# Four chained attention layers with range-checked softmax and a general fallback

A Trainium2 kernel in Tile, and a series of changes to it. Each change is traced through the code, then its result is given.

For each image the kernel runs four attention layers on N = 4096 tokens of C = 64 channels, held as two stacked halves of 64 partitions. `fast_path` takes softmax exponentials without subtracting a maximum, lets `in_range` record whether every reciprocal sum stayed within bounds, and `general_path` runs under `tc.If(n_bad > 0)` otherwise. In each layer TensorE writes scores into the two-slot pool `ps_s`, ScalarE turns them into `p` tiles in SBUF, and TensorE sums values into banks of the four-slot pool `ps_a`. VectorE adds the partial softmax sums and normalises, and GpSimd does the range test. `pipeline` issues `first` for two trips, then `then` for trips `lag` behind, and the framework derives the semaphore waits from tile accesses and slot reuse.

## The inputs

The reference program's inputs, by name, type and shape:

~~~text
x: float32 [4, 64, 64, 64]
L0_conv_Wq: float32 [64, 64]
L0_conv_bq: float32 [64]
L0_conv_Wk: float32 [64, 64]
L0_conv_bk: float32 [64]
L0_conv_Wv: float32 [64, 64]
L0_conv_bv: float32 [64]
L0_conv_gamma: float32 [1]
L1_conv_w_theta: float32 [64, 8]
L1_conv_w_phi: float32 [64, 8]
L1_conv_w_g: float32 [64, 32]
L1_conv_w_o: float32 [32, 64]
L1_conv_b_o: float32 [64]
L1_conv_u_theta: float32 [8]
L1_conv_u_phi: float32 [8]
L1_conv_u_g: float32 [32]
L1_conv_u_o: float32 [64]
L1_conv_sigma: float32 []
L2_conv_gn_w: float32 [64]
L2_conv_gn_b: float32 [64]
L2_conv_Wq: float32 [64, 64]
L2_conv_bq: float32 [64]
L2_conv_Wk: float32 [64, 64]
L2_conv_bk: float32 [64]
L2_conv_Wv: float32 [64, 64]
L2_conv_bv: float32 [64]
L2_conv_Wp: float32 [64, 64]
L2_conv_bp: float32 [64]
L3_conv_gamma: float32 [64]
L3_conv_beta: float32 [64]
L3_conv_wq: float32 [64, 64]
L3_conv_bq: float32 [64]
L3_conv_wk: float32 [64, 64]
L3_conv_bk: float32 [64]
L3_conv_wv: float32 [64, 64]
L3_conv_bv: float32 [64]
L3_conv_wp: float32 [64, 64]
L3_conv_bp: float32 [64]
~~~

## The kernel

This version passes the check below. Parts that the changes do not touch are left out, as marked.

~~~python
from contextlib import ExitStack
import concourse.bass as bass
import concourse.tile as tile
from concourse import mybir
from concourse.bass import ds
from concourse.masks import make_identity
FP = mybir.dt.float32
I32 = mybir.dt.int32
AF = mybir.ActivationFunctionType
ALU = mybir.AluOpType
AX = mybir.AxisListType
PSUM = bass.MemoryType.PSUM
SUM_MIN, SUM_MAX = 1e-25, 1e30
def general_path(tc: tile.TileContext, a: dict, out: bass.AP):
    ctx = ExitStack()
    with ctx:
        nc = tc.nc
        x = a["x"]
        B, H, W, C = x.shape
        N = H * W
        P = 128
        NB = N // P
        CH = 1024
        NCH = N // CH
        const = ctx.enter_context(tc.tile_pool(name="const", bufs=1))
        small = ctx.enter_context(tc.tile_pool(name="small", bufs=4))
        xin_p = ctx.enter_context(tc.tile_pool(name="xin", bufs=2))
        xa_p = ctx.enter_context(tc.tile_pool(name="xa", bufs=2))
        qk_p = ctx.enter_context(tc.tile_pool(name="qk", bufs=1))
        v_p = ctx.enter_context(tc.tile_pool(name="v", bufs=2))
        p_p = ctx.enter_context(tc.tile_pool(name="p", bufs=9))
        pt_p = ctx.enter_context(tc.tile_pool(name="pt", bufs=3))
        o_p = ctx.enter_context(tc.tile_pool(name="o", bufs=2))
        ps_s = ctx.enter_context(tc.tile_pool(name="ps_s", bufs=2, space=PSUM))
        ps_t = ctx.enter_context(tc.tile_pool(name="ps_t", bufs=2, space=PSUM))
        ps_o = ctx.enter_context(tc.tile_pool(name="ps_o", bufs=2, space=PSUM))
        def s_tile():
            return ps_s.tile([P, CH], FP, tag="s", name="s")
        def t_tile():
            return ps_t.tile([P, 512], FP, tag="t", name="t")
        def o_tile():
            return ps_o.tile([P, 512], FP, tag="o", name="o")
        def load_x(b):
            t = xin_p.tile([P, NB, C], FP, tag="xin", name="xin")
            half = NB // 2
            src = x[b].rearrange("h w c -> (h w) c").rearrange("(t p) c -> p t c", p=P)
            nc.sync.dma_start(t[:, :half, :], src[:, :half, :])
            nc.sync.dma_start(t[:, half:, :], src[:, half:, :])
            return t
        xin = load_x(0)
        def ctile(shape, name):
            return const.tile(shape, FP, tag=name, name=name)
        def column(dst, src):
            nc.scalar.dma_start(dst, src.rearrange("(c o) -> c o", o=1))
        def rows(dst, src):
            nc.scalar.dma_start(dst, src.partition_broadcast(dst.shape[0]))
        ident = ctile([P, P], "ident")
        make_identity(nc, ident)
        ones = ctile([C, C], "ones")
        nc.gpsimd.memset(ones, 1.0)
        avg2 = ctile([C, C], "avg2")
        nc.gpsimd.memset(avg2, 1.0 / (2 * N))
        avg3 = ctile([C, 8, C // 8], "avg3")
        nc.gpsimd.memset(avg3, 1.0 / (C // 8 * N))
        for base, mult in ((0, 1), (C // 8 - 1, -1)):
            nc.gpsimd.affine_select(
                out=avg3, in_=avg3, compare_op=ALU.is_ge, fill=0.0, base=base,
                pattern=[[-mult * (C // 8), 8], [0, C // 8]], channel_multiplier=mult,
            )
        avg3 = avg3.rearrange("p g j -> p (g j)")
        def twice(name, src):
            t = ctile([C, 2, C], name)
            for i in range(2):
                nc.scalar.dma_start(t[:, i, :], src)
            return t.rearrange("p i f -> p (i f)")
        def column_twice(name, src):
            t = ctile([P, 1], name)
            for i in range(2):
                column(t[i * C : (i + 1) * C, :], src)
            return t
# ... lines 81 to 132 left out
            def col(name):
                return ctile([r, 1], f"{name}_{n}")
            def inverse_norm(dst, squares):
                nc.scalar.activation(dst, squares, AF.Sqrt)
                nc.vector.tensor_scalar(dst, dst, 1e-12, None, ALU.add)
                nc.vector.reciprocal(dst, dst)
# ... lines 139 to 171 left out
        def scores(dst, q, blk, k, c, kk, step):
            for i in range(2):
                r = slice(i * step, i * step + kk)
                nc.tensor.matmul(
                    dst[:, ds(i * 512, 512)],
                    q[r, ds(blk * P, P)],
                    k[r, ds(c * CH + i * 512, 512)],
                    start=True, stop=True,
                )
        def project(dst, w, rhs, m, evacuate):
            for c in range(NCH):
                s = s_tile()
                for i in range(2):
                    nc.tensor.matmul(
                        s[:m, ds(i * 512, 512)], w, rhs[:, ds(c * CH + i * 512, 512)],
                        start=True, stop=True,
                    )
                evacuate(c, dst, s)
        def biased(bias):
            def evacuate(c, dst, s):
                if c % 2 == 0:
                    nc.vector.tensor_scalar(dst[:, ds(c * CH, CH)], s, bias, None, ALU.add)
                else:
                    nc.scalar.activation(dst[:, ds(c * CH, CH)], s, AF.Identity, bias=bias)
            return evacuate
        def values(v, w, bias, rhs):
            for g in range(NB // 8):
                t = t_tile().rearrange("p (i f) -> p i f", f=C)
                for i in range(8):
                    nc.tensor.matmul(t[:, i, :], rhs[:, ds((g * 8 + i) * P, P)], w, start=True, stop=True)
                nc.vector.tensor_tensor(
                    v[:, g * 8 : g * 8 + 8, 0:C], t, bias.unsqueeze(1).to_broadcast([P, 8, C]), ALU.add
                )
        def attention(q, k, v, kk, step, nch, d, group, finish):
# ... lines 206 to 209 left out
            def stage_s(u):
                blk, c = divmod(u, nch)
                if c == 0:
                    nms[blk] = small.tile([P, nch], FP, tag=f"nm{nch}", name="nm")
                s = s_tile()
                scores(s, q, blk, k, c, kk, step)
                return s
            def stage_exp(u, s):
                blk, c = divmod(u, nch)
                nm = nms[blk]
                nc.vector.tensor_reduce(nm[:, c : c + 1], s, AX.X, ALU.max, negate=True)
                p = p_p.tile([P, CH], FP, tag="p", name="p")
                nc.scalar.activation(p, s, AF.Exp, bias=nm[:, c : c + 1])
                return p
            def stage_t(u, p):
                pt = pt_p.tile([P, 8, P], FP, tag="pt", name="pt")
                for h in range(2):
                    t = t_tile().rearrange("p (i f) -> p i f", f=P)
                    for i in range(4):
                        nc.tensor.transpose(t[:, i, :], p[:, ds((4 * h + i) * P, P)], ident)
                    if h == 0:
                        nc.vector.tensor_copy(pt[:, 0:4, :], t)
                    else:
                        nc.scalar.copy(pt[:, 4:8, :], t)
                return pt
# ... lines 235 to 248 left out
            def combine(blk, o):
# ... lines 250 to 252 left out
                if i == 0:
                    on[g] = o_p.tile([P, group, d], FP, tag=f"on{d}", name="on")
                if nch == 1:
                    total = o[:, 0, :]
                else:
                    least = small.tile([P, 1], FP, tag="least", name="least")
                    nc.vector.tensor_reduce(least, nm, AX.X, ALU.min)
                    wgt = small.tile([P, nch], FP, tag="wgt", name="wgt")
                    nc.scalar.activation(wgt, nm, AF.Exp, bias=least, scale=-1.0)
                    ow = small.tile([P, nch, d], FP, tag="ow", name="ow")
# ... lines 263 to 265 left out
                    total = small.tile([P, d], FP, tag="total", name="total")
                    nc.vector.tensor_reduce(total, ow.rearrange("p c f -> p f c"), AX.X, ALU.add)
                rz = small.tile([P, 1], FP, tag="rz", name="rz")
# ... lines 269 to 282 left out
        def transposed(o, d, name):
            t = t_tile()
            for i in range(4):
                nc.tensor.transpose(t[:d, ds(i * P, P)], o[:, i, :], ident)
            oT = o_p.tile([d, 512], FP, tag=name, name=name)
            nc.scalar.copy(oT, t[:d, :])
            return oT
        def big(name):
            return qk_p.tile([P, N], FP, tag=name, name=name)
        def xa(name):
            return xa_p.tile([C, N], FP, tag="xa", name=name)
        def layer0(xin):
# ... lines 295 to 303 left out
            v = v_p.tile([P, NB, C + 1], FP, tag="v", name="v0")
            values(v, wv0, bv0, xT)
            acc = [o_tile(), o_tile(), t_tile(), t_tile()]
            LAG = 6
            ps, vs, nms, zs = {}, {}, {}, {}
            for u in range(NB * NCH + LAG):
                if u < NB * NCH:
                    i, c = divmod(u, NCH)
                    if c == 0:
                        nms[i] = small.tile([P, NCH], FP, tag="nm0", name="nm0")
                        zs[i] = small.tile([P, NCH], FP, tag="z0", name="z0")
# ... lines 315 to 318 left out
                    p = ps[u] = p_p.tile([P, CH], FP, tag="p", name="p")
                    nc.scalar.activation(p, s, AF.Exp, bias=nm[:, c : c + 1], accum_out=z[:, c : c + 1])
                    if c == NCH - 1:
                        least = small.tile([P, 1], FP, tag="least", name="least")
                        nc.vector.tensor_reduce(least, nm, AX.X, ALU.min)
                        wgt = small.tile([P, NCH], FP, tag="wgt", name="wgt")
                        nc.scalar.activation(wgt, nm, AF.Exp, bias=least, scale=-1.0)
                        nc.vector.tensor_tensor(z, z, wgt, ALU.mult)
                        rz = small.tile([P, 1], FP, tag="rz", name="rz")
# ... lines 328 to 330 left out
                        vs[i] = o_p.tile([P, NCH, C], FP, tag="vs", name="vs")
# ... lines 332 to 354 left out
        def layer1(x1):
            q, k = big("q"), big("k")
            def plain(c, dst, s):
                (nc.vector.tensor_copy if c % 2 else nc.scalar.copy)(dst[:64, ds(c * CH, CH)], s[:64, :])
            def pooled(c, dst, s):
                nc.vector.tensor_reduce(
                    dst[:96, ds(c * (CH // 4), CH // 4)].rearrange("p (a b) -> p a b", b=W // 2),
                    s[:96, :].rearrange("p (a i b j) -> p a b i j", i=2, b=W // 2, j=2),
                    AX.XY, ALU.max,
                )
            project(q, wth1, x1, 64, plain)
            project(k, wpg1, x1, 96, pooled)
            M = N // 4
            g = v_p.tile([P, M // P, D2 + 1], FP, tag="g", name="g1")
# ... lines 369 to 374 left out
            def finish(i, o):
                oT = transposed(o, D2 + 1, "oT1")
                cols = ds(i * 512, 512)
                t = t_tile()
                nc.tensor.matmul(t[:C, :], wo1, oT, start=True, stop=True)
                nc.vector.scalar_tensor_tensor(
                    x2[:, cols], t[:C, :], sigma1, x1[:, cols], ALU.mult, ALU.add
                )
            attention(q, k, g, D8, 32, 1, D2 + 1, 4, finish)
            return x2
        def inverse_deviation(dst, var, eps):
            nc.vector.tensor_scalar(dst, var, eps, None, ALU.add)
            nc.scalar.activation(dst, dst, AF.Sqrt)
            nc.vector.reciprocal(dst, dst)
        def layer2(x2):
            G = C // 2
            xc, sq = big("q"), big("k")
            grouped = lambda ap: ap.rearrange("p (g r) -> p g r", g=G)
            stat = small.tile([C, G], FP, tag="stat2", name="stat2")
            mean = small.tile([C, G], FP, tag="mean2", name="mean2")
# ... lines 395 to 398 left out
            nc.vector.tensor_tensor(
                grouped(xc[:C, :]), grouped(x2),
                mean.unsqueeze(2).to_broadcast([C, G, N // G]), ALU.subtract,
            )
            nc.scalar.activation(sq[:C, :], xc[:C, :], AF.Square)
            stat = small.tile([C, G], FP, tag="stat2", name="stat2")
# ... lines 405 to 407 left out
            rstd = small.tile([C, G], FP, tag="rstd2", name="rstd2")
            inverse_deviation(rstd, t[:C, :G], 1e-5)
            fac = small.tile([C, C], FP, tag="fac2", name="fac2")
            nc.vector.tensor_tensor(
                fac.rearrange("p (g j) -> p g j", j=2), gw2.rearrange("p (g j) -> p g j", j=2),
                rstd.unsqueeze(2).to_broadcast([C, G, 2]), ALU.mult,
            )
            xn = xa("xn2").rearrange("p (h c) -> p h c", c=H)
            xnc = xn.rearrange("p h c -> p c h")
            nc.vector.tensor_tensor(
                xnc, xc[:C, :].rearrange("p (c h) -> p c h", h=W),
                fac.unsqueeze(2).to_broadcast([C, H, W]), ALU.mult,
            )
            nc.vector.tensor_tensor(xn, xn, gb2.unsqueeze(1).to_broadcast([C, W, H]), ALU.add)
            q, k = big("q"), big("k")
            v = v_p.tile([P, NB, H + 1], FP, tag="v", name="v2")
            nc.gpsimd.memset(v[:, :, H : H + 1], 1.0)
            for g in range(W // 4):
                t = t_tile().rearrange("p (h i f) -> p h i f", h=4, i=2)
# ... lines 427 to 432 left out
                for i, dst in enumerate((q, k)):
                    nc.vector.tensor_tensor(
                        dst[:, ds(g * 4 * C, 4 * C)].rearrange("p (h f) -> p h f", f=C), t[:, :, i, :],
                        bqk2[:, i, :].unsqueeze(1).to_broadcast([P, 4, C]), ALU.add,
                    )
            xe = xn.rearrange("p (t r) c -> p r t c", r=2)
            for g in range(NB // 8):
                t = t_tile()
                for r in range(2):
# ... lines 442 to 450 left out
            def finish(g, o):
                for r in range(2):
                    t = t_tile()
                    rr = slice(r * C, (r + 1) * C)
                    nc.tensor.matmul(t[:C, :], wp2[rr, :], o[rr, :, 0:H], start=True, stop=True)
                    nc.vector.scalar_tensor_tensor(
                        x3v[:, r, 8 * g : 8 * g + 8, :], t[:C, :].rearrange("p (t c) -> p t c", c=H), bp2,
                        x2v[:, r, 8 * g : 8 * g + 8, :], ALU.add, ALU.add,
                    )
            attention(q, k, v, H, H, NCH, H + 1, 8, finish)
            return x3
        def layer3(x3, dst):
            h, sq = xa("h3"), big("k")
            stat = small.tile([C, 1], FP, tag="stat3", name="stat3")
# ... lines 465 to 467 left out
            mean = small.tile([C, 1], FP, tag="mean3", name="mean3")
            nc.vector.tensor_copy(mean, t[:C, 0:1])
            nc.vector.tensor_scalar(h, x3, mean, None, ALU.subtract)
            stat = small.tile([C, 1], FP, tag="stat3", name="stat3")
# ... lines 472 to 474 left out
            fac = small.tile([C, 1], FP, tag="fac3", name="fac3")
# ... lines 476 to 481 left out
            v = v_p.tile([P, NB, C + 1], FP, tag="v", name="v3")
            nc.gpsimd.memset(v[:, :, C : C + 1], 1.0)
            values(v, wv3, bv3, h)
            def finish(g, o):
                oT = transposed(o, C + 1, "oT3")
                t = t_tile().rearrange("p (i f) -> p i f", f=C)
                for i in range(4):
                    nc.tensor.matmul(t[:, i, :], oT[:, ds(i * P, P)], wp3, start=True, stop=False)
                    nc.tensor.matmul(
                        t[:, i, :], h[:, ds((g * 4 + i) * P, P)], ident[:C, :C], start=False, stop=True
                    )
                y = o_p.tile([P, 4, C], FP, tag="y", name="y")
                nc.vector.tensor_copy(y, t[:, 0:4, :])
                nc.sync.dma_start(dst[:, g * 4 : g * 4 + 4, :], y)
# ... lines 496 to 498 left out
        for b in range(B):
            here = xin
            if b + 1 < B:
                xin = load_x(b + 1)
            dst = out[b].rearrange("h w c -> (h w) c").rearrange("(t p) c -> p t c", p=P)
            layer3(layer2(layer1(layer0(here))), dst)
def fast_path(tc: tile.TileContext, a: dict, out: bass.AP, bad):
    nc = tc.nc
    x = a["x"]
    B, H, W, C = x.shape
    N = H * W
    P = 128
    W2 = W // 2
    S = N // 2
    NC = S // 512
    NB = N // P
    D8, D2 = C // 8, C // 2
    ctx = ExitStack()
    pool = lambda name, bufs, **kw: ctx.enter_context(tc.tile_pool(name=name, bufs=bufs, **kw))
    const, small = pool("const", 1), pool("small", 4)
    xin_p, xa_p, qk_p, v_p = pool("xin", 2), pool("xa", 3), pool("qk", 1), pool("v", 2)
    p_p, z_p, o_p = pool("p", 10), pool("z", 2), pool("o", 2)
    ps_s, ps_a = pool("ps_s", 2, space=PSUM), pool("ps_a", 4, space=PSUM)
    def s_tile():
        return ps_s.tile([P, 1024], FP, tag="s", name="s")
    def a_tile(name):
        return ps_a.tile([P, 512], FP, tag="a", name=name)
    def tokens(ap):
        return ap.rearrange("(k r) (i w) c -> r w k i c", r=4, i=2)
    def load_x(b):
        t = xin_p.tile([P, NB // 2, 2, C], FP, tag="xin", name="xin")
        src = tokens(x[b])
        for r in range(4):
            for i in range(2):
                nc.sync.dma_start(t[r * W2 : (r + 1) * W2, :, i, :], src[r, :, :, i, :])
        return t
    def ctile(shape, name):
        return const.tile(shape, FP, tag=name, name=name)
    load = nc.scalar.dma_start
    def column(name, src, reps=2):
        t = ctile([P, 1], name)
        n = P // reps
        for i in range(reps):
            load(t[i * n : (i + 1) * n, :], src.rearrange("(c o) -> c o", o=1))
        return t
    def rows(dst, src):
        load(dst, src.partition_broadcast(dst.shape[0]))
    def diagonal(name, src):
        t = ctile([P, P], name)
        nc.gpsimd.memset(t, 0.0)
        for i in range(2):
            load(t[i * C : (i + 1) * C, i * C : (i + 1) * C], src)
        return t
    def fourfold(name, src):
        t = ctile([P, P], name)
        for i in range(2):
            for j in range(2):
                load(t[i * C : (i + 1) * C, j * C : (j + 1) * C], src)
        return t
# ... lines 558 to 560 left out
    ones = ctile([P, P], "ones")
    nc.gpsimd.memset(ones, 1.0)
    ok = ctile([P, 512], "ok")
    nc.gpsimd.memset(ok, 1.0)
    wq0, wk0, wv0 = fourfold("wq0", a["L0_conv_Wq"]), diagonal("wk0", a["L0_conv_Wk"]), diagonal("wv0", a["L0_conv_Wv"])
    bq0, bk0 = column("bq0", a["L0_conv_bq"]), column("bk0", a["L0_conv_bk"])
# ... lines 567 to 570 left out
    avg2 = ctile([P, P], "avg2")
    nc.gpsimd.memset(avg2, 1.0 / (2 * N))
    avg16 = ctile([P, 16, D8], "avg16")
    nc.gpsimd.memset(avg16, 1.0 / (D8 * N))
    for base, mult in ((0, 1), (D8 - 1, -1)):
        nc.gpsimd.affine_select(
            out=avg16, in_=avg16, compare_op=ALU.is_ge, fill=0.0, base=base,
            pattern=[[-mult * D8, 16], [0, D8]], channel_multiplier=mult,
        )
    avg3 = ctile([P, 2, 8, D8], "avg3")
    for i in range(2):
        nc.gpsimd.tensor_tensor(avg3[:, i, :, :], avg16[:, 0:8, :], avg16[:, 8:16, :], ALU.add)
    avg3 = avg3.rearrange("p i g j -> p (i g j)")
    sigma1 = ctile([P, 1], "sigma1")
# ... lines 585 to 604 left out
    for i, n in enumerate(("Wq", "Wk", "Wv", "Wp")):
        for j in range(2):
            load(wl2[:, i, j, :], a["L2_conv_" + n])
    wt = a_tile("wt").rearrange("p (i f) -> p i f", f=C)
    for i in range(4):
        nc.tensor.transpose(wt[:, i, :], wl2[:, i, :, :].rearrange("p j f -> p (j f)"), ident[:C, :C])
# ... lines 611 to 615 left out
    def spectral(n, dsts, factor=None):
# ... lines 617 to 622 left out
        def col(name):
            return ctile([P, 1], f"{name}_{n}")
        def inverse_norm(dst, squares):
            nc.scalar.activation(dst, squares, AF.Sqrt)
            nc.vector.tensor_scalar(dst, dst, 1e-12, None, ALU.add)
            nc.vector.reciprocal(dst, dst)
# ... lines 629 to 631 left out
        nc.vector.tensor_tensor(sq, t, t, ALU.mult)
        pt = a_tile("pt")
        nc.tensor.matmul(pt[:, 0:1], ones[:r, :], sq[:r, :], start=True, stop=True)
        inverse_norm(rn, pt[:, 0:1])
        nc.vector.tensor_tensor(t, t, rn, ALU.mult)
        vb = ctile([P, P], "vb_" + n)
        nc.vector.tensor_scalar(vb, ones, t, None, ALU.mult)
        pt = a_tile("pt")
        nc.tensor.matmul(pt[:, :d], vb[:r, :], w[:r, :], start=True, stop=True)
        s = ctile([P, d], "s_" + n)
# ... lines 642 to 655 left out
    for t in (wth1, wpg1, *wo1):
        nc.gpsimd.memset(t, 0.0)
    every = slice(0, P)
    half = lambda i: slice(i * C, (i + 1) * C)
    quarter = lambda q: slice(q * 32, q * 32 + 32)
    spectral("theta", [(wth1[half(q % 2), q * 32 : q * 32 + D8], half(q % 2), slice(0, D8)) for q in range(4)])
    spectral("phi", [(wpg1[:, q * 32 : q * 32 + D8], every, slice(0, D8)) for q in range(4)])
    spectral("g", [(wpg1[:, q * 32 + D8 : q * 32 + 2 * D8], every, slice(q * D8, q * D8 + D8)) for q in range(4)])
    spectral(
        "o",
        [(wo1[q // 2][quarter(q), half(q % 2)], quarter(q), slice(0, C)) for q in range(4)],
        factor=sigma1,
    )
    def evacuate(i, dst, src, bias=None):
        if i % 2:
            if bias is None:
                nc.vector.tensor_copy(dst, src)
            else:
                nc.vector.tensor_scalar(dst, src, bias, None, ALU.add)
        elif bias is None:
            nc.scalar.copy(dst, src)
        else:
            nc.scalar.activation(dst, src, AF.Identity, bias=bias)
    def chunk(c):
        return ds(c * 512, 512)
    def project_stacked(dst, w, rhs, bias, odd):
        for j in range(NC // 2):
            s = s_tile()
            for i in range(2):
                nc.tensor.matmul(s[:, chunk(i)], w, rhs[:, chunk(2 * j + i)], start=True, stop=True)
            evacuate(j + odd, dst[:, ds(j * 1024, 1024)], s, bias)
    def project_twice(dst, w, rhs, bias, odd):
        for c in range(NC):
            s = s_tile()
            for i in range(2):
                nc.tensor.matmul(s[:, chunk(i)], w[half(i), :], rhs[half(i), chunk(c)], start=True, stop=True)
            evacuate(c + odd, dst[:, :, chunk(c)], s.rearrange("p (i f) -> p i f", i=2), bias)
    def values(v, w, rhs, bias):
        for g in range(2):
            s = s_tile()
            for k in range(8):
                nc.tensor.matmul(s[:, ds(k * P, P)], rhs[:, ds((g * 8 + k) * P, P)], w, start=True, stop=True)
            nc.vector.tensor_tensor(
                v[:, g * 16 : g * 16 + 16, :], s.rearrange("p (k f) -> p k f", f=C),
                bias.unsqueeze(1).to_broadcast([P, 16, C]), ALU.add,
            )
    def in_range(r, width):
        o, t = ok[:, 0:width], o_p.tile([P, 512], FP, tag="holds", name="holds")[:, 0:width]
        for bound, holds in ((1.0 / SUM_MAX, ALU.is_ge), (1.0 / SUM_MIN, ALU.is_le)):
            nc.gpsimd.tensor_scalar(t, r, bound, None, holds)
            nc.gpsimd.tensor_tensor(o, o, t, ALU.mult)
    def xa(name):
        return xa_p.tile([P, S], FP, tag="xa", name=name)
    def twofold(name):
        return qk_p.tile([P, 2, S], FP, tag=name, name=name)
    def pipeline(n, lag, first, then, hooks):
        for u in range(0, n + lag, 2):
            for i in (u, u + 1):
                if i < n:
                    first(i)
            for i in (u - lag, u - lag + 1):
                if 0 <= i < n:
                    then(i)
                    for f in hooks.pop(i, ()):
                        f()
        for u in sorted(hooks):
            for f in hooks[u]:
                f()
    def layer0(xin):
        xT = xa("x0")
        for g in range(NC):
            t = a_tile("t")
            for i in range(4):
                nc.tensor.transpose(t[:, ds(i * P, P)], xin[:, g * 4 + i, :, :].rearrange("p i c -> p (i c)"), ident)
            evacuate(g, xT[:, chunk(g)], t)
        q, k = twofold("q"), qk_p.tile([P, S], FP, tag="ks", name="k")
        project_twice(q, wq0, xT, bq0, 0)
        project_stacked(k, wk0, xT, bk0, 0)
        v = v_p.tile([P, NB, C], FP, tag="v", name="v")
        values(v, wv0, xT, bv0)
        acc = [a_tile("acc") for _ in range(NC)]
        rz = z_p.tile([P, NB], FP, tag="rz", name="rz")
        ps, vs, zs = {}, {}, {}
        def first(u):
            m, c = divmod(u, NC)
            if c == 0:
                zs[m] = small.tile([P, NC], FP, tag="z0", name="z0")
            s = s_tile()
            for i in range(2):
                nc.tensor.matmul(
                    s[:, chunk(i)], q[half(i), m % 2, ds(m // 2 * P, P)], k[half(i), chunk(c)],
                    start=True, stop=True,
                )
            p = ps[u] = p_p.tile([P, 1024], FP, tag="p", name="p")
            nc.scalar.activation(p, s, AF.Exp, accum_out=zs[m][:, c : c + 1])
            if c == NC - 1:
                z = small.tile([P, 1], FP, tag="zsum", name="zsum")
                nc.vector.tensor_reduce(z, zs.pop(m), AX.X, ALU.add)
                nc.vector.reciprocal(rz[:, m : m + 1], z)
                vs[m] = o_p.tile([P, C], FP, tag="vs", name="vs")
                nc.vector.tensor_scalar(vs[m], v[:, m, :], rz[:, m : m + 1], None, ALU.mult)
        def then(u):
            m, c = divmod(u, NC)
            p = ps.pop(u)
            for i in range(2):
                nc.tensor.matmul(
                    acc[c][half(i), :], vs[m], p[:, chunk(i)], start=(m == 0), stop=(m == NB - 1)
                )
        pipeline(NB * NC, 6, first, then, {})
        in_range(rz, NB)
        x1 = xa("x1")
        for c in range(NC):
            nc.vector.scalar_tensor_tensor(x1[:, chunk(c)], acc[c], gamma0, xT[:, chunk(c)], ALU.mult, ALU.add)
        return x1
    def layer1(x1):
        th = qk_p.tile([P, S], FP, tag="ks", name="th")
        project_stacked(th, wth1, x1, None, 0)
        M = N // 4
        pg = qk_p.tile([P, M], FP, tag="pg", name="pg")
        for c in range(NC):
            s = s_tile()
            for i in range(2):
                nc.tensor.matmul(s[:, chunk(i)], wpg1[half(i), :], x1[half(i), chunk(c)], start=True, stop=True)
            nc.vector.tensor_reduce(
                pg[:, ds(c * 256, 256)].rearrange("p (a b) -> p a b", b=16),
                s.rearrange("p (a i b j) -> p a b i j", i=2, b=16, j=2), AX.XY, ALU.max,
            )
        g = v_p.tile([P, M // P, 4, D8], FP, tag="g", name="g")
        s = s_tile()
        for k in range(M // P):
            nc.tensor.transpose(s[:, ds(k * P, P)], pg[:, ds(k * P, P)], ident)
        nc.vector.tensor_copy(g, s.rearrange("p (k q f) -> p k q f", q=4, f=32)[:, :, :, D8 : 2 * D8])
        x2 = xa("x2")
        NK = M // P
        ps, accs, zaccs = {}, {}, {}
        def first(u):
            j, k = divmod(u // 2, NK)
            e = u % 2
            s = s_tile()
            for i in range(2):
                r = slice((2 * e + i) * 32, (2 * e + i) * 32 + D8)
                nc.tensor.matmul(s[:, chunk(i)], pg[r, ds(k * P, P)], th[r, chunk(2 * j + e)], start=True, stop=True)
            p = ps[u] = p_p.tile([P, 1024], FP, tag="p", name="p")
            nc.scalar.activation(p, s, AF.Exp)
            if k == 0:
                if e == 0:
                    zaccs[j] = z_p.tile([P, 2, 1024], FP, tag="zacc", name="zacc")
                nc.vector.tensor_copy(zaccs[j][:, e, :], p)
            else:
                nc.vector.tensor_tensor(zaccs[j][:, e, :], zaccs[j][:, e, :], p, ALU.add)
        def then(u):
            j, k = divmod(u // 2, NK)
            e = u % 2
            if k == 0 and e == 0:
                accs[j] = a_tile("acc")
            p = ps.pop(u)
            for i in range(2):
                nc.tensor.matmul(
                    accs[j][quarter(2 * e + i), :], g[:, k, :, :].rearrange("p q f -> p (q f)"), p[:, chunk(i)],
                    start=(k == 0), stop=(k == NK - 1),
                )
        def finish(j):
            z = a_tile("zt")
            for q in range(4):
                nc.tensor.matmul(
                    z[quarter(q), :], ones[:, 0:32], zaccs[j][:, q // 2, chunk(q % 2)], start=True, stop=True
                )
            r = o_p.tile([P, 512], FP, tag="r", name="r")
            nc.vector.reciprocal(r, z)
            in_range(r, 512)
            o = o_p.tile([P, 512], FP, tag="o", name="o")
            nc.vector.tensor_tensor(o, accs.pop(j), r, ALU.mult)
            for e in range(2):
                t = a_tile("t")
                nc.tensor.matmul(t, wo1[e], o, start=True, stop=True)
                c = chunk(2 * j + e)
                nc.vector.scalar_tensor_tensor(x2[:, c], t, bo1, x1[:, c], ALU.add, ALU.add)
        pipeline(4 * NK, 2, first, then, {2 * NK - 1 + 4: [lambda: finish(0)], 4 * NK: [lambda: finish(1)]})
        return x2
    def attention(q, k, v, finish):
        ps, accs, zaccs = {}, {}, {}
        def first(u):
            c, j = divmod(u, NB)
            s = s_tile()
            for i in range(2):
                for e in range(2):
                    nc.tensor.matmul(
                        s[half(e), chunk(i)], k[half(i), j % 2, ds(j // 2 * P + e * C, C)], q(i, c),
                        start=True, stop=True,
                    )
            p = ps[u] = p_p.tile([P, 1024], FP, tag="p", name="p")
            nc.scalar.activation(p, s, AF.Exp)
            if j == 0:
                zaccs[c] = z_p.tile([P, 1024], FP, tag="zacc", name="zacc")
                nc.vector.tensor_copy(zaccs[c], p)
            else:
                nc.vector.tensor_tensor(zaccs[c], zaccs[c], p, ALU.add)
        def then(u):
            c, j = divmod(u, NB)
            if j == 0:
                accs[c] = [a_tile("acc") for _ in range(2)]
            p = ps.pop(u)
            for e in range(2):
                for i in range(2):
                    nc.tensor.matmul(
                        accs[c][e][half(i), :], v[half(e), j, :], p[half(e), chunk(i)],
                        start=(j == 0), stop=(j == NB - 1),
                    )
        def normalise(c):
            z = s_tile()[:, 0:512]
            for i in range(2):
                nc.tensor.matmul(z[half(i), :], ones[:, 0:C], zaccs[c][:, chunk(i)], start=True, stop=True)
            r = o_p.tile([P, 512], FP, tag="r", name="r")
            nc.vector.reciprocal(r, z)
            in_range(r, 512)
            o = o_p.tile([P, 512], FP, tag="o", name="o")
            acc = accs.pop(c)
            nc.scalar.copy(o, acc[0])
            nc.vector.tensor_tensor(o, o, acc[1], ALU.add)
            nc.vector.tensor_tensor(o, o, r, ALU.mult)
            hold[c] = o
        hold = {}
        hooks = {}
        for c in range(NC):
            end = c * NB + NB - 1
            hooks.setdefault(end + 2, []).append(lambda c=c: normalise(c))
            for d, f in enumerate(finish):
                hooks.setdefault(end + 4 + 2 * d, []).append(lambda c=c, f=f: f(c, hold))
        pipeline(NC * NB, 2, first, then, hooks)
    def inverse_deviation(dst, var, eps):
        nc.vector.tensor_scalar(dst, var, eps, None, ALU.add)
        nc.scalar.activation(dst, dst, AF.Sqrt)
        nc.vector.reciprocal(dst, dst)
    def layer2(x2):
        G = H // 2
        xc, sq = xa("xc"), qk_p.tile([P, S], FP, tag="ks", name="sq")
        grouped = lambda ap: ap.rearrange("p (g r) -> p g r", g=G)
        small_tile = lambda name: small.tile([P, G], FP, tag=name, name=name)
        stat, mean = small_tile("stat2"), small_tile("mean2")
        nc.vector.tensor_reduce(stat, grouped(x2), AX.X, ALU.add)
        t = a_tile("t")
        nc.tensor.matmul(t[:, 0:G], avg2, stat, start=True, stop=True)
        nc.vector.tensor_copy(mean, t[:, 0:G])
        nc.vector.tensor_tensor(
            grouped(xc), grouped(x2), mean.unsqueeze(2).to_broadcast([P, G, S // G]), ALU.subtract
        )
        nc.scalar.activation(sq, xc, AF.Square)
        stat = small_tile("stat2")
        nc.vector.tensor_reduce(stat, grouped(sq), AX.X, ALU.add)
        t = a_tile("t")
        nc.tensor.matmul(t[:, 0:G], avg2, stat, start=True, stop=True)
        rstd = small_tile("rstd2")
        inverse_deviation(rstd, t[:, 0:G], 1e-5)
        fac = small.tile([P, G, 2], FP, tag="fac2", name="fac2")
        nc.vector.tensor_tensor(
            fac, gw2.rearrange("p (g j) -> p g j", j=2), rstd.unsqueeze(2).to_broadcast([P, G, 2]), ALU.mult
        )
        xn = xa("xn").rearrange("p (w h) -> p w h", h=H)
        nc.vector.tensor_tensor(
            xn.rearrange("p w h -> p h w"), xc.rearrange("p (h w) -> p h w", w=W2),
            fac.rearrange("p g j -> p (g j)").unsqueeze(2).to_broadcast([P, H, W2]), ALU.mult,
        )
        nc.vector.tensor_tensor(xn, xn, gb2.unsqueeze(1).to_broadcast([P, W2, H]), ALU.add)
        q, k = twofold("q"), twofold("k")
        for g in range(W2 // 4):
            s = s_tile().rearrange("p (i w j f) -> p i w j f", i=2, w=4, j=2)
            for w in range(4):
                for i in range(2):
                    for d in range(2):
                        nc.tensor.matmul(
                            s[half(d), i, w, :, :].rearrange("p j f -> p (j f)"),
                            xn[half(i), 4 * g + w, :], wqk2[half(i), :], start=True, stop=True,
                        )
            for j, (dst, bias) in enumerate(((q, bq2), (k, bk2))):
                for i in range(2):
                    nc.vector.tensor_tensor(
                        dst[:, i, ds(g * 256, 256)].rearrange("p (w f) -> p w f", f=C), s[:, i, :, j, :],
                        bias.unsqueeze(1).to_broadcast([P, 4, C]), ALU.add,
                    )
        v = v_p.tile([P, NB // 2, 2, H], FP, tag="v", name="v")
        xe = xn.rearrange("p (t e) h -> p e t h", e=2)
        for g in range(2):
            s = s_tile()
            for i in range(2):
                for e in range(2):
                    nc.tensor.matmul(
                        s[half(e), chunk(i)], wv2[half(i), :], xe[half(i), e, 8 * g : 8 * g + 8, :],
                        start=True, stop=True,
                    )
# ... lines 945 to 951 left out
        def turn(c, hold):
            o = hold.pop(c)
            t = a_tile("t")
            for i in range(4):
                nc.tensor.transpose(t[:, ds(i * P, P)], o[:, ds(i * P, P)], ident)
            hold[c] = oT = o_p.tile([P, 4, 2, H], FP, tag="oT", name="oT")
            nc.scalar.copy(oT, t.rearrange("p (t i h) -> p t i h", t=4, i=2))
        def last(c, hold):
            oT = hold.pop(c)
            for e in range(2):
                t = a_tile("t")
                for i in range(2):
                    nc.tensor.matmul(t[half(i), 0:256], wp2[half(e), :], oT[half(e), :, i, :], start=True, stop=True)
                nc.vector.scalar_tensor_tensor(
                    x3v[:, e, 4 * c : 4 * c + 4, :], t[:, 0:256].rearrange("p (t h) -> p t h", h=H), bp2,
                    x2v[:, e, 4 * c : 4 * c + 4, :], ALU.add, ALU.add,
                )
        attention(
            lambda i, c: q[half(i), i, chunk(c)], k, v.rearrange("p t i h -> p (t i) h"), [turn, last]
        )
        return x3
    def layer3(x3, dst):
        h, sq = xa("h3"), qk_p.tile([P, S], FP, tag="ks", name="sq")
        col = lambda name: small.tile([P, 1], FP, tag=name, name=name)
        stat, mean = col("stat3"), col("mean3")
        nc.vector.tensor_reduce(stat, x3, AX.X, ALU.add)
        t = a_tile("t")
        nc.tensor.matmul(t[:, 0:1], avg3, stat, start=True, stop=True)
        nc.vector.tensor_copy(mean, t[:, 0:1])
        nc.vector.tensor_scalar(h, x3, mean, None, ALU.subtract)
        stat = col("stat3")
        nc.scalar.activation(sq, h, AF.Square, accum_out=stat)
        t = a_tile("t")
        nc.tensor.matmul(t[:, 0:1], avg3, stat, start=True, stop=True)
        fac = col("fac3")
# ... lines 987 to 989 left out
        q, k = qk_p.tile([P, S], FP, tag="ks", name="q"), twofold("k")
        project_stacked(q, wq3, h, bq3, 0)
        project_twice(k, wk3, h, bk3, 0)
        v = v_p.tile([P, NB, C], FP, tag="v", name="v")
        values(v, wv3, h, bv3)
        def project(c, hold):
            o = hold.pop(c)
            t = a_tile("t")
            nc.tensor.matmul(t, wp3, o, start=True, stop=True)
            hold[c] = y = o_p.tile([P, 512], FP, tag="y", name="y")
            nc.vector.scalar_tensor_tensor(y, t, bp3, h[:, chunk(c)], ALU.add, ALU.add)
        def store(c, hold):
            y = hold.pop(c)
            t = a_tile("t")
            for i in range(4):
                nc.tensor.transpose(t[:, ds(i * P, P)], y[:, ds(i * P, P)], ident)
            yT = o_p.tile([P, 4, 2, C], FP, tag="yT", name="yT")
            nc.scalar.copy(yT, t.rearrange("p (k i c) -> p k i c", k=4, i=2))
            for r in range(4):
                for i in range(2):
                    nc.sync.dma_start(
                        dst[r, :, 4 * c : 4 * c + 4, i, :], yT[r * W2 : (r + 1) * W2, :, i, :]
                    )
# ... lines 1013 to 1018 left out
    least = small.tile([P, 1], FP, tag="least", name="least")
# ... lines 1020 to 1025 left out
def conv_seq_kernel(tc: tile.TileContext, a: dict, out: bass.AP):
    nc = tc.nc
    with tc.tile_pool(name="flag", bufs=1) as flag:
        bad = flag.tile([1, 1], I32, name="bad")
        fast_path(tc, a, out, bad)
        n_bad = nc.values_load(bad[0:1, 0:1], min_val=0, max_val=128, skip_runtime_bounds_check_because="it is a count of 128 partitions")
        with tc.If(n_bad > 0):
            general_path(tc, a, out)
_INS = [
# ... lines 1035 to 1042 left out
def kernel(**inputs):
# ... lines 1044 to 1050 left out
    for name in _INS:
# ... lines 1052 to 1055 left out
        args[name] = nc.dram_tensor(
# ... lines 1057 to 1059 left out
    out = nc.dram_tensor("out_0_dram", shape, FP, kind="ExternalOutput").ap()
# ... lines 1061 to 1065 left out
~~~

## The check

Each version is built for the chip and then run in the instruction-level simulator with its race detector on. The run must end, and the outputs must be finite and agree with the reference within bounds. A version can fail by a data race (a PSUM bank conflict among them), a semaphore race, a deadlock, NaN or inf, wrong values, a read of memory that it has not written, or a refusal by the build. The simulator fills memory that was never written with NaN and refuses most reads of bytes that still belong to an earlier tile. Tile gives a tile its slot at its first write; tiles of one tag take their slots in the order in which the code first writes them, while other ready work may be reordered; a deadlock over slots is found when the kernel is built.

## Change 1, to the kernel above

~~~diff
--- before.py
+++ after.py
@@ -742,10 +742,11 @@
                 zs[m] = small.tile([P, NC], FP, tag="z0", name="z0")
             s = s_tile()
             for i in range(2):
-                nc.tensor.matmul(
-                    s[:, chunk(i)], q[half(i), m % 2, ds(m // 2 * P, P)], k[half(i), chunk(c)],
-                    start=True, stop=True,
-                )
+                for e in range(2):
+                    nc.tensor.matmul(
+                        s[half(e), chunk(i)], q[half(i), m % 2, ds(m // 2 * P + e * C, C)], k[half(i), chunk(c)],
+                        start=True, stop=True,
+                    )
             p = ps[u] = p_p.tile([P, 1024], FP, tag="p", name="p")
             nc.scalar.activation(p, s, AF.Exp, accum_out=zs[m][:, c : c + 1])
             if c == NC - 1:
@@ -838,11 +839,9 @@
             c, j = divmod(u, NB)
             s = s_tile()
             for i in range(2):
-                for e in range(2):
-                    nc.tensor.matmul(
-                        s[half(e), chunk(i)], k[half(i), j % 2, ds(j // 2 * P + e * C, C)], q(i, c),
-                        start=True, stop=True,
-                    )
+                nc.tensor.matmul(
+                    s[:, chunk(i)], k[half(i), j % 2, ds(j // 2 * P, P)], q(i, c), start=True, stop=True
+                )
             p = ps[u] = p_p.tile([P, 1024], FP, tag="p", name="p")
             nc.scalar.activation(p, s, AF.Exp)
             if j == 0:
~~~

In `layer0`, `first` now forms each score chunk with two matmuls of C stationary columns, one per partition half of `s`, while `attention` replaces such a pair by one matmul of P columns. Two things are to be checked: whether each `start=True` matmul in `layer0` leaves the other half of its bank of `s` intact, and whether the merged matmul in `attention` puts every key on the partition that `then` expects.

`s` is [P, 1024] fp32, so `chunk(0)` and `chunk(1)` are one 2 KiB bank each. In `first`, `e = 0` writes partitions 0-63 of a bank and `e = 1` partitions 64-127 of it, each with `start=True, stop=True`. The Trainium skill's PSUM page says that such a matmul clears only written-bits, never data, and only over the 32-partition quadrants it writes. Quadrants 0-1 and 2-3 therefore leave each other intact. The two values of `i` read different row halves and write different banks. Stationary column `m // 2 * P + e * C + f` lands on partition `e * C + f`, where one matmul of P columns put it.

In `attention`, column `j // 2 * P + t` of `k` lands on partition t, for t from 0 to 127. The replaced pair sent column `e * C + f` of the same block to partition `e * C + f`, the same row. `then` multiplies `v[half(e), j, :]` with `p[half(e), chunk(i)]`, so every key still meets its own value, and each value of `i` keeps a bank of `s` to itself.

Verdict: it passes the check.

Result: the version passed the check.

## Change 2, on top of change 1

~~~diff
--- before.py
+++ after.py
@@ -1,4 +1,5 @@
 from contextlib import ExitStack
+from itertools import zip_longest
 import concourse.bass as bass
 import concourse.tile as tile
 from concourse import mybir
@@ -517,7 +518,7 @@
     pool = lambda name, bufs, **kw: ctx.enter_context(tc.tile_pool(name=name, bufs=bufs, **kw))
     const, small = pool("const", 1), pool("small", 4)
     xin_p, xa_p, qk_p, v_p = pool("xin", 2), pool("xa", 3), pool("qk", 1), pool("v", 2)
-    p_p, z_p, o_p = pool("p", 10), pool("z", 2), pool("o", 2)
+    p_p, z_p, o_p, vs_p = pool("p", 10), pool("z", 2), pool("o", 2), pool("vs", 4)
     ps_s, ps_a = pool("ps_s", 2, space=PSUM), pool("ps_a", 4, space=PSUM)
     def s_tile():
         return ps_s.tile([P, 1024], FP, tag="s", name="s")
@@ -753,16 +754,27 @@
                 z = small.tile([P, 1], FP, tag="zsum", name="zsum")
                 nc.vector.tensor_reduce(z, zs.pop(m), AX.X, ALU.add)
                 nc.vector.reciprocal(rz[:, m : m + 1], z)
-                vs[m] = o_p.tile([P, C], FP, tag="vs", name="vs")
+                vs[m] = vs_p.tile([P, C], FP, tag="vs", name="vs")
                 nc.vector.tensor_scalar(vs[m], v[:, m, :], rz[:, m : m + 1], None, ALU.mult)
-        def then(u):
-            m, c = divmod(u, NC)
-            p = ps.pop(u)
-            for i in range(2):
-                nc.tensor.matmul(
-                    acc[c][half(i), :], vs[m], p[:, chunk(i)], start=(m == 0), stop=(m == NB - 1)
-                )
-        pipeline(NB * NC, 6, first, then, {})
+        def add(t, e):
+            m = 2 * t // NC
+            for c in (2 * t % NC, 2 * t % NC + 1):
+                p = ps[2 * t + c % 2]
+                for i in range(2):
+                    nc.tensor.matmul(
+                        acc[c][half(i), :], vs[m][half(e), :], p[half(e), chunk(i)],
+                        start=(m == 0 and e == 0), stop=(m == NB - 1 and e == 1),
+                    )
+                    yield
+        pairs = NB * NC // 2
+        for t in range(pairs + 4):
+            if t < pairs:
+                first(2 * t)
+                first(2 * t + 1)
+            lower = add(t - 3, 0) if 0 <= t - 3 < pairs else ()
+            upper = add(t - 4, 1) if 0 <= t - 4 < pairs else ()
+            for _ in zip_longest(lower, upper):
+                pass
         in_range(rz, NB)
         x1 = xa("x1")
         for c in range(NC):
@@ -839,9 +851,11 @@
             c, j = divmod(u, NB)
             s = s_tile()
             for i in range(2):
-                nc.tensor.matmul(
-                    s[:, chunk(i)], k[half(i), j % 2, ds(j // 2 * P, P)], q(i, c), start=True, stop=True
-                )
+                for e in range(2):
+                    nc.tensor.matmul(
+                        s[half(e), chunk(i)], k[half(i), j % 2, ds(j // 2 * P + e * C, C)], q(i, c),
+                        start=True, stop=True,
+                    )
             p = ps[u] = p_p.tile([P, 1024], FP, tag="p", name="p")
             nc.scalar.activation(p, s, AF.Exp)
             if j == 0:
~~~

The value sums of `layer0` are split by row half into interleaved `add` generators three and four pairs behind, `vs` moves to `vs_p`, and `attention` scores return to two column halves. Two things are to be checked: whether the ten `p` slots cover every tile still awaiting its upper half, and whether interleaved matmuls of different row halves never meet in one bank of `acc`.

`first` writes `p` for u = 2t and 2t + 1 in iteration t; the upper half is read in iteration t + 4. When `p[2t + 1]` is written, tiles 2t - 8 to 2t + 1 are in use, ten for ten slots. `p[2t]` takes the slot of `p[2t - 10]`, last read in iteration t - 1, so the slots suffice.

Within one iteration the lower and upper generators serve neighbouring pairs, one on `acc` banks 0 and 1, the other on 2 and 3. In the next iteration they swap. Iteration 3 writes `acc[0][half(0), :]` from rows 0-63 of `vs[0]`; iteration 4 writes it from rows 64-127, with the same `vs[0]` and `p[0]`, so no new wait arises.

PE's newest proof of its own completion comes through `s`: u = 9 waits for the `Exp` of u = 7, hence for scores issued before the lower matmul. The Trainium skill's PSUM page leaves such row-tile writes to one bank for software to synchronize. Twelve matmuls, four of them on the earlier write's array tile, stand between this pair, but the check requires an ordering wait: a data race.

Verdict: it fails with a data race.

Result: the version failed with a data race.

~~~text
PsumBankConflict: PSUM bank conflict (core 0): PE WRITE(acc_459) and the earlier PE WRITE(acc_459) both use PSUM bank 7, partitions 0-31, and nothing orders them: the earlier instruction is PE instruction #89 and engine PE is only synchronized with PE instructions through #88. PSUM collision: two Tensor Engine matmuls from different row tiles (stationary operands at SBUF partitions 0 and 64, tiling mode 64x64) write the same PSUM bank quadrant (partitions 0-63 and 0-63) without ordering. The PE array runs different row tiles of one tiling mode concurrently; on trn2 this is NRT error 1004 (PSUM_COLLISION) at 4 or more fp32 columns per matmul and silently wrong sums at 1-2 columns. Order the two with a semaphore wait, or put them on different banks. (neuron-cc's scheduler fences such pairs, in a pass concourse does not run; Tile serializes the accesses to each PSUM bank.)
[cut]
~~~

## Change 3, on top of change 1

~~~diff
--- before.py
+++ after.py
@@ -518,6 +518,7 @@
     const, small = pool("const", 1), pool("small", 4)
     xin_p, xa_p, qk_p, v_p = pool("xin", 2), pool("xa", 3), pool("qk", 1), pool("v", 2)
     p_p, z_p, o_p = pool("p", 10), pool("z", 2), pool("o", 2)
+    vs_p, vu_p = pool("vs", 4), pool("vu", 1)
     ps_s, ps_a = pool("ps_s", 2, space=PSUM), pool("ps_a", 4, space=PSUM)
     def s_tile():
         return ps_s.tile([P, 1024], FP, tag="s", name="s")
@@ -753,16 +754,36 @@
                 z = small.tile([P, 1], FP, tag="zsum", name="zsum")
                 nc.vector.tensor_reduce(z, zs.pop(m), AX.X, ALU.add)
                 nc.vector.reciprocal(rz[:, m : m + 1], z)
-                vs[m] = o_p.tile([P, C], FP, tag="vs", name="vs")
-                nc.vector.tensor_scalar(vs[m], v[:, m, :], rz[:, m : m + 1], None, ALU.mult)
-        def then(u):
-            m, c = divmod(u, NC)
-            p = ps.pop(u)
-            for i in range(2):
-                nc.tensor.matmul(
-                    acc[c][half(i), :], vs[m], p[:, chunk(i)], start=(m == 0), stop=(m == NB - 1)
+        pairs = NB * NC // 2
+        def scale(t, e, dst):
+            if 0 <= t < pairs:
+                m = 2 * t // NC
+                nc.gpsimd.tensor_tensor(
+                    dst[half(e), :], v[half(e), m, :], rz[half(e), m : m + 1].to_broadcast([C, C]), ALU.mult
                 )
-        pipeline(NB * NC, 6, first, then, {})
+        def add(t, e, vs):
+            if 0 <= t < pairs:
+                m = 2 * t // NC
+                for c in (2 * t % NC, 2 * t % NC + 1):
+                    p = ps[2 * t + c % 2]
+                    for i in range(2):
+                        nc.tensor.matmul(
+                            acc[c][half(i), :], vs[half(e), :], p[half(e), chunk(i)],
+                            start=(m == 0 and e == 0), stop=(m == NB - 1 and e == 1),
+                        )
+                        yield
+        for t in range(pairs + 4):
+            if t >= 3:
+                vs = vs_p.tile([P, C], FP, tag="vs", name="vs")
+                scale(t - 3, 0, vs)
+                scale(t - 4, 1, vs)
+            if t < pairs:
+                first(2 * t)
+                first(2 * t + 1)
+            if t >= 3:
+                lower, upper = add(t - 3, 0, vs), add(t - 4, 1, vs)
+                for row_tile in (lower, upper) * 4:
+                    next(row_tile, None)
         in_range(rz, NB)
         x1 = xa("x1")
         for c in range(NC):
@@ -839,9 +860,11 @@
             c, j = divmod(u, NB)
             s = s_tile()
             for i in range(2):
-                nc.tensor.matmul(
-                    s[:, chunk(i)], k[half(i), j % 2, ds(j // 2 * P, P)], q(i, c), start=True, stop=True
-                )
+                for e in range(2):
+                    nc.tensor.matmul(
+                        s[half(e), chunk(i)], k[half(i), j % 2, ds(j // 2 * P + e * C, C)], q(i, c),
+                        start=True, stop=True,
+                    )
             p = ps[u] = p_p.tile([P, 1024], FP, tag="p", name="p")
             nc.scalar.activation(p, s, AF.Exp)
             if j == 0:
~~~

In `layer0`, GpSimd now scales each half of `vs` per pair, interleaved `add` generators accumulate by row half, `vu_p` is opened, and `attention` scores return to two column halves. Two things are to be checked: whether every column of `rz` that `scale` reads is written earlier in the code, and whether each `add` reads only the half of `vs` scaled for its own pair.

`scale` for pair t - 3 reads column m = (t - 3) // 2 of `rz`. `first` writes that column at u = 4m + 3, in iteration 2m + 1, which is t - 2 or t - 3; pair t - 4 lies further back. Every column read is written earlier in the code.

In iteration t, `half(0)` of the new `vs` belongs to pair t - 3 and `half(1)` to pair t - 4. `add(t - 3, 0, vs)` and `add(t - 4, 1, vs)` read exactly those halves.

The banks of `acc` decide. Iteration 3 writes `acc[0][half(0), :]` from row half 0; iteration 4 writes it from row half 1. That upper matmul waits for GpSimd's `scale(0, 1, vs)`, but `vs_p` has four slots, so this second tile takes a free one and `scale` waits for no matmul of iteration 3. The scores of u = 9 wait for the `Exp` of u = 7, whose scores stand before the lower matmul. No wait covers the lower write, so two row halves write one bank unordered. Twelve matmuls stand between them, but the ordering wait the check requires is missing.

Verdict: it fails with a data race.

Result: the version failed with a data race.

~~~text
PsumBankConflict: PSUM bank conflict (core 0): PE WRITE(acc_462) and the earlier PE WRITE(acc_462) both use PSUM bank 7, partitions 0-31, and nothing orders them: the earlier instruction is PE instruction #89 and engine PE is only synchronized with PE instructions through #88. PSUM collision: two Tensor Engine matmuls from different row tiles (stationary operands at SBUF partitions 0 and 64, tiling mode 64x64) write the same PSUM bank quadrant (partitions 0-63 and 0-63) without ordering. The PE array runs different row tiles of one tiling mode concurrently; on trn2 this is NRT error 1004 (PSUM_COLLISION) at 4 or more fp32 columns per matmul and silently wrong sums at 1-2 columns. Order the two with a semaphore wait, or put them on different banks. (neuron-cc's scheduler fences such pairs, in a pass concourse does not run; Tile serializes the accesses to each PSUM bank.)
[cut]
~~~

## Change 4, on top of change 1

~~~diff
--- before.py
+++ after.py
@@ -518,6 +518,7 @@
     const, small = pool("const", 1), pool("small", 4)
     xin_p, xa_p, qk_p, v_p = pool("xin", 2), pool("xa", 3), pool("qk", 1), pool("v", 2)
     p_p, z_p, o_p = pool("p", 10), pool("z", 2), pool("o", 2)
+    vs_p = pool("vs", 1)
     ps_s, ps_a = pool("ps_s", 2, space=PSUM), pool("ps_a", 4, space=PSUM)
     def s_tile():
         return ps_s.tile([P, 1024], FP, tag="s", name="s")
@@ -753,16 +754,36 @@
                 z = small.tile([P, 1], FP, tag="zsum", name="zsum")
                 nc.vector.tensor_reduce(z, zs.pop(m), AX.X, ALU.add)
                 nc.vector.reciprocal(rz[:, m : m + 1], z)
-                vs[m] = o_p.tile([P, C], FP, tag="vs", name="vs")
-                nc.vector.tensor_scalar(vs[m], v[:, m, :], rz[:, m : m + 1], None, ALU.mult)
-        def then(u):
-            m, c = divmod(u, NC)
-            p = ps.pop(u)
-            for i in range(2):
-                nc.tensor.matmul(
-                    acc[c][half(i), :], vs[m], p[:, chunk(i)], start=(m == 0), stop=(m == NB - 1)
+        pairs = NB * NC // 2
+        def scale(t, e, dst):
+            if 0 <= t < pairs:
+                m = 2 * t // NC
+                nc.gpsimd.tensor_tensor(
+                    dst[half(e), :], v[half(e), m, :], rz[half(e), m : m + 1].to_broadcast([C, C]), ALU.mult
                 )
-        pipeline(NB * NC, 6, first, then, {})
+        def add(t, e, vs):
+            if 0 <= t < pairs:
+                m = 2 * t // NC
+                for c in (2 * t % NC, 2 * t % NC + 1):
+                    p = ps[2 * t + c % 2]
+                    for i in range(2):
+                        nc.tensor.matmul(
+                            acc[c][half(i), :], vs[half(e), :], p[half(e), chunk(i)],
+                            start=(m == 0 and e == 0), stop=(m == NB - 1 and e == 1),
+                        )
+                        yield
+        for t in range(pairs + 4):
+            if t >= 3:
+                vs = vs_p.tile([P, C], FP, tag="vs", name="vs")
+                scale(t - 3, 0, vs)
+                scale(t - 4, 1, vs)
+            if t < pairs:
+                first(2 * t)
+                first(2 * t + 1)
+            if t >= 3:
+                lower, upper = add(t - 3, 0, vs), add(t - 4, 1, vs)
+                for row_tile in (lower, upper) * 4:
+                    next(row_tile, None)
         in_range(rz, NB)
         x1 = xa("x1")
         for c in range(NC):
@@ -839,9 +860,11 @@
             c, j = divmod(u, NB)
             s = s_tile()
             for i in range(2):
-                nc.tensor.matmul(
-                    s[:, chunk(i)], k[half(i), j % 2, ds(j // 2 * P, P)], q(i, c), start=True, stop=True
-                )
+                for e in range(2):
+                    nc.tensor.matmul(
+                        s[half(e), chunk(i)], k[half(i), j % 2, ds(j // 2 * P + e * C, C)], q(i, c),
+                        start=True, stop=True,
+                    )
             p = ps[u] = p_p.tile([P, 1024], FP, tag="p", name="p")
             nc.scalar.activation(p, s, AF.Exp)
             if j == 0:
~~~

In `layer0`, GpSimd now scales each half of `vs` into a one-slot pool `vs_p`, interleaved `add` generators accumulate by row half, and `attention` scores return to two column halves. Two things are to be checked: whether the single `vs` slot can be released by one iteration's matmuls before the next `scale` without a circular wait, and whether the ten `p` slots cover the longer lag.

In iteration t the two `scale` calls fill the only `vs` slot, and eight matmuls of the same iteration (four in the first and the last such iteration) read it. The next iteration's first write waits for those eight. They in turn need this iteration's `scale`, `p` tiles made three and four iterations back, and `acc` banks already held. None of these waits for a later `scale`, so no circle closes.

The same wait orders the banks. Lower and upper serve neighbouring pairs, so one is on `acc[0]` and `acc[1]` while the other is on `acc[2]` and `acc[3]`, and they swap each iteration. Every `add` matmul of iteration t + 1 waits for a `scale` into the reused slot, which waited for all eight matmuls of iteration t. A bank changes row half only after the earlier writes have completed.

`p[2t]` and `p[2t + 1]` are last read by the upper half in iteration t + 4. Once `first(2t + 1)` has run, tiles 2t - 8 to 2t + 1 are in use: ten, the size of `p_p`. `p[2t]` takes the slot of `p[2t - 10]`, whose last reader stands in iteration t - 1.

Verdict: it passes the check.

Result: the version passed the check.

## Change 5, to the kernel above

~~~diff
--- before.py
+++ after.py
@@ -838,11 +838,9 @@
             c, j = divmod(u, NB)
             s = s_tile()
             for i in range(2):
-                for e in range(2):
-                    nc.tensor.matmul(
-                        s[half(e), chunk(i)], k[half(i), j % 2, ds(j // 2 * P + e * C, C)], q(i, c),
-                        start=True, stop=True,
-                    )
+                nc.tensor.matmul(
+                    s[:, chunk(i)], k[half(i), j % 2, ds(j // 2 * P, P)], q(i, c), start=True, stop=True
+                )
             p = ps[u] = p_p.tile([P, 1024], FP, tag="p", name="p")
             nc.scalar.activation(p, s, AF.Exp)
             if j == 0:
~~~

In `attention`, the two score matmuls of C stationary columns per chunk become one of P columns that writes all partitions of `s`. Two things are to be checked: whether the slice `ds(j // 2 * P, P)` of `k` puts each key on the partition of `s` where `v` has it, and whether the matmuls for the two values of `i`, reading different row halves, write different banks of `s`.

The replaced pair sent stationary column `j // 2 * P + e * C + f` to partition `e * C + f`. The merged matmul sends column `j // 2 * P + t` to partition t, the same row with t = 64e + f. In `layer2`, `xe` splits the image columns by parity `e`, and its matmul writes `s[half(e), chunk(i)]`, so the values of odd columns sit on partitions 64-127. The `k` columns for odd w are likewise the second 64 of each block of P. `then` pairs `v[half(e), j, :]` with `p[half(e), chunk(i)]`, so keys and values still agree.

`s` holds 1024 fp32 per partition, two banks of 2 KiB. `i = 0` reads rows 0-63 and writes `chunk(0)`; `i = 1` reads rows 64-127 and writes `chunk(1)`, the other bank. Each bank receives one matmul with `start=True, stop=True`, so its clearing of written-bits has no partial sum to hurt. The next tile in that slot waits for the `Exp` that read both banks. In `then`, row half `e` still has its own tile `accs[c][e]`.

Verdict: it passes the check.

Result: the version passed the check.

## Change 6, on top of change 1

~~~diff
--- before.py
+++ after.py
@@ -1,4 +1,5 @@
 from contextlib import ExitStack
+from itertools import zip_longest
 import concourse.bass as bass
 import concourse.tile as tile
 from concourse import mybir
@@ -518,6 +519,7 @@
     const, small = pool("const", 1), pool("small", 4)
     xin_p, xa_p, qk_p, v_p = pool("xin", 2), pool("xa", 3), pool("qk", 1), pool("v", 2)
     p_p, z_p, o_p = pool("p", 10), pool("z", 2), pool("o", 2)
+    vs_p, vu_p = pool("vs", 4), pool("vu", 1)
     ps_s, ps_a = pool("ps_s", 2, space=PSUM), pool("ps_a", 4, space=PSUM)
     def s_tile():
         return ps_s.tile([P, 1024], FP, tag="s", name="s")
@@ -753,16 +755,31 @@
                 z = small.tile([P, 1], FP, tag="zsum", name="zsum")
                 nc.vector.tensor_reduce(z, zs.pop(m), AX.X, ALU.add)
                 nc.vector.reciprocal(rz[:, m : m + 1], z)
-                vs[m] = o_p.tile([P, C], FP, tag="vs", name="vs")
+                vs[m] = vs_p.tile([P, C], FP, tag="vs", name="vs")
                 nc.vector.tensor_scalar(vs[m], v[:, m, :], rz[:, m : m + 1], None, ALU.mult)
-        def then(u):
-            m, c = divmod(u, NC)
-            p = ps.pop(u)
-            for i in range(2):
-                nc.tensor.matmul(
-                    acc[c][half(i), :], vs[m], p[:, chunk(i)], start=(m == 0), stop=(m == NB - 1)
-                )
-        pipeline(NB * NC, 6, first, then, {})
+        def add(t, e):
+            m = 2 * t // NC
+            w = vs[m][half(e), :]
+            if e == 1 or t == 0:
+                w = vu_p.tile([P, C], FP, tag="vu", name="vu")[half(e), :]
+                nc.gpsimd.tensor_copy(w, vs[m][half(e), :])
+            for c in (2 * t % NC, 2 * t % NC + 1):
+                p = ps[2 * t + c % 2]
+                for i in range(2):
+                    nc.tensor.matmul(
+                        acc[c][half(i), :], w, p[half(e), chunk(i)],
+                        start=(m == 0 and e == 0), stop=(m == NB - 1 and e == 1),
+                    )
+                    yield
+        pairs = NB * NC // 2
+        for t in range(pairs + 4):
+            if t < pairs:
+                first(2 * t)
+                first(2 * t + 1)
+            lower = add(t - 3, 0) if 0 <= t - 3 < pairs else ()
+            upper = add(t - 4, 1) if 0 <= t - 4 < pairs else ()
+            for _ in zip_longest(lower, upper):
+                pass
         in_range(rz, NB)
         x1 = xa("x1")
         for c in range(NC):
@@ -839,9 +856,11 @@
             c, j = divmod(u, NB)
             s = s_tile()
             for i in range(2):
-                nc.tensor.matmul(
-                    s[:, chunk(i)], k[half(i), j % 2, ds(j // 2 * P, P)], q(i, c), start=True, stop=True
-                )
+                for e in range(2):
+                    nc.tensor.matmul(
+                        s[half(e), chunk(i)], k[half(i), j % 2, ds(j // 2 * P + e * C, C)], q(i, c),
+                        start=True, stop=True,
+                    )
             p = ps[u] = p_p.tile([P, 1024], FP, tag="p", name="p")
             nc.scalar.activation(p, s, AF.Exp)
             if j == 0:
~~~

In `layer0`, value sums split by row half into interleaved `add` generators, which copy upper halves and the first lower half of `vs` into one-slot `vu`; `attention` scores return to two column halves. Two things are to be checked: whether each `vu` tile's last matmul precedes the next tile's first write in code order, and whether the `vs` and `p` slots last until the upper half is used.

A `vu` tile is made by `add(0, 0)` in iteration 3 and then by each upper generator, one per iteration. `zip_longest` runs both generators to the end, so a tile's four matmuls precede the next copy in the code, and one slot serves. `vs[m]` is written in iteration 2m + 1 and last read in 2m + 5, while `vs[m + 4]` comes in 2m + 9. The `p` tiles in use number ten, 2t - 8 to 2t + 1, for ten slots.

What remains is the row half on each bank. In iteration 4 the upper generator writes `acc[0][half(0), :]` from partitions 64-127. In iteration 5 the lower generator, advanced first, writes the same output from `vs[1][half(0), :]`, without a copy. It needs `vs[1]`, scaled in iteration 3, and `p[4]`, both older than that upper write.

The scores of u = 11 wait for the `Exp` of u = 9, whose scores also precede the upper write. The `vu` wait of iteration 5 sits on an upper matmul that comes after this lower one, so the two writes are unordered: a data race. Fourteen matmuls stand between them, but the check requires a wait.

Verdict: it fails with a data race.

Result: the version failed with a data race.

~~~text
PsumBankConflict: PSUM bank conflict (core 0): PE WRITE(acc_462) and the earlier PE WRITE(acc_462) both use PSUM bank 7, partitions 0-31, and nothing orders them: the earlier instruction is PE instruction #102 and engine PE is only synchronized with PE instructions through #100. PSUM collision: two Tensor Engine matmuls from different row tiles (stationary operands at SBUF partitions 64 and 0, tiling mode 64x64) write the same PSUM bank quadrant (partitions 0-63 and 0-63) without ordering. The PE array runs different row tiles of one tiling mode concurrently; on trn2 this is NRT error 1004 (PSUM_COLLISION) at 4 or more fp32 columns per matmul and silently wrong sums at 1-2 columns. Order the two with a semaphore wait, or put them on different banks. (neuron-cc's scheduler fences such pairs, in a pass concourse does not run; Tile serializes the accesses to each PSUM bank.)
[cut]
~~~
